# A change to a kernel

A Trainium2 kernel in raw Bass. Each change is traced through the code before it is run; then its result is given, and at the end why.

## The inputs

From the reference program:

~~~python
kernel_name = 'mk_macaron_d2_jaxref_r8_f25a0c'
~~~

The reference program's inputs, by name, type and shape:

~~~text
L0_attn_x: float32 [2, 1024, 128]
L0_attn_A_param: float32 [128]
L0_attn_B_vec: float32 [128]
L0_attn_C_vec: float32 [128]
L0_attn_D_vec: float32 [128]
L0_attn_W_proj: float32 [128, 128]
L0_attn_b_proj: float32 [128]
L0_attn_gamma: float32 [128]
L0_attn_beta: float32 [128]
L0_ffn_router_w: float32 [128, 16]
L0_ffn_router_b: float32 [16]
L0_ffn_gate_up_proj: float32 [16, 128, 256]
L0_ffn_gate_up_bias: float32 [16, 256]
L0_ffn_down_proj: float32 [16, 128, 128]
L0_ffn_down_bias: float32 [16, 128]
L1_attn_Wq: float32 [128, 128]
L1_attn_Wk: float32 [128, 128]
L1_attn_Wv: float32 [128, 128]
L1_attn_Wo: float32 [128, 128]
L1_attn_W_down_kv: float32 [128, 32]
L1_attn_W_up_k: float32 [32, 128]
L1_attn_W_up_v: float32 [32, 128]
L1_ffn_base_w: float32 [128, 128]
L1_ffn_base_b: float32 [128]
L1_ffn_gate_w: float32 [10, 128]
L1_ffn_lora_A: float32 [8, 16, 128]
L1_ffn_lora_B: float32 [8, 128, 16]
~~~

## The kernel

This version passes the check below. Parts that the changes do not touch are left out, as marked.

~~~python
import numpy as np
import concourse.bass as bass
from concourse import mybir
from contextlib import ExitStack
F32 = mybir.dt.float32
F32R = mybir.dt.float32r
ALU = mybir.AluOpType
ACT = mybir.ActivationFunctionType
AX = mybir.AxisListType
D = 128
NB, L = 2, 1024
T = NB * L
CH = 512
NC = T // CH
TPC = CH // 128
EPS = 1e-5
E0, TOP0 = 16, 4
E1, TOP1, TRUE1, RANK = 10, 2, 8, 16
LIMIT, ALPHA = 7.0, 1.702
GLU_AT_LIMIT = LIMIT / (1.0 + float(np.exp(-ALPHA * LIMIT)))
SENTINEL, TAKEN = 3.0e38, -3.0e38
LN_FFN0A, LN_SSM, LN_INNER, LN_FFN0B, LN_FFN1A, LN_ATTN, LN_FFN1B = range(7)
X_FFN0A, X_FFN0B, X_FFN1A, X_ATTN, X_FFN1B = range(5)
H, HD = 16, 8
LAT = 32
G4, HG = 4, 4
KB = L // 128
QC = L // CH
SCALE = float(np.float32(1.0) / (np.sqrt(np.float32(D)) + np.float32(1e-8)))
CLAMP = 1.0e4
# ... lines 31 to 36 stand in the diff
JOBS = 2 * NC * E0
UP_ON_ACT = (6, 24, 28, 38, 47, 59, 60, 70, 76, 86, 87, 92, 96, 104, 108)
BASE = {"in": (-14, -10, 2, 9), "ssm": (20, 34, 50, 66)}
STEPS = {
    "pe": {"in": {"take_in": 0, "t2": 4, "logits": 6, "scores": 10},
           "ssm": {"t1": 0, "t2": 4, "proj": 10, "inner_t1": 11, "inner_t2": 15, "b_t1": 20, "b_t2": 24, "logits": 30, "scores": 36}},
    "act": {"in": {"take_in": 0, "rows": 3, "hi": 5, "exp": 8, "out": 12},
           "ssm": {"rows": 3, "copy": 5, "gelu": 8, "inner_rows": 14, "scale": 16, "b_rows": 23, "hi": 25, "exp": 32, "out": 37}},
    "dve": {"in": {"stats": 0, "lo": 5, "pick": 6, "drop": 6, "total": 9, "share": 9},
           "ssm": {"stats": 0, "scan_in": 5, "scan": 6, "resid": 10, "inner_stats": 11, "b_stats": 20, "lo": 25, "pick": 30, "drop": 30, "total": 32, "share": 35}},
    "pool": {"in": {"norm": 1},
           "ssm": {"norm": 0, "y": 7, "gelu_lo": 9, "inner_norm": 12, "add": 16, "b_norm": 21}},
# ... lines 49 to 55 left out
FIRST_SLOT = min(BASE["in"])
LOOP_NORMS = [(BASE["in"][c], LN_FFN0A, c) for c in range(NC)] + \
             [(BASE["ssm"][c] + STEPS["dve"]["ssm"][name], n, c) for c in range(NC)
# ... lines 59 to 61 left out
STAGES = {
    "ffn1a": {"norm": 0, "t1": 0, "stats": 0, "rows": 1, "t2": 1, "hi": 2, "lo": 2, "logits": 2, "pick": 3,
              "drop": 3, "exp": 3, "total": 4, "share": 4, "scores": 4, "out": 5, "z": 5, "z_copy": 5, "zs": 5, "zs_hi": 6, "zs_lo": 6,
              "back": 6, "add": 7, "b_t1": 8, "b_stats": 8, "b_norm": 8, "b_rows": 9, "b_t2": 9, "b_hi": 10,
              "b_lo": 10},
    "ffn1b": {"norm": 0, "t1": 0, "stats": 0, "rows": 1, "t2": 1, "hi": 2, "lo": 2, "logits": 2, "pick": 3,
              "drop": 3, "exp": 3, "total": 4, "share": 4, "scores": 4, "out": 5, "z": 5, "z_copy": 5, "zs": 5, "zs_hi": 7, "zs_lo": 7,
              "back": 7, "add": 8, "turn": 9, "copy": 10},
}
ORDERS = {
    "ffn1a": {
        "pe": ["b_t1", "t1", "back", "z", "scores", "logits", "t2", "b_t2"],
        "act": ["zs_hi", "out", "z_copy", "hi", "rows", "exp", "b_hi", "b_rows"],
        "dve": ["add", "zs_lo", "total", "share", "pick", "drop", "lo", "zs", "stats", "b_lo", "b_stats"],
        "pool": ["b_norm", "norm"],
    },
    "ffn1b": {
        "pe": ["turn", "z", "back", "scores", "t1", "logits", "t2"],
        "act": ["copy", "zs_hi", "out", "hi", "rows", "exp", "z_copy"],
        "dve": ["add", "zs_lo", "total", "share", "pick", "drop", "lo", "zs", "stats"],
        "pool": ["norm"],
    },
}
def nth(group, c):
    return group * NC + c + 1
def norm_at(n, c):
    return NORMS.index((n, c))
def nth_hi(n, c):
# ... lines 90 to 95 stand in the diff
    ctx = ExitStack()
    with ctx:
        def sb(name, shape, dt=F32):
            return ctx.enter_context(nc.sbuf_tensor(name, shape, dt))
        def sem(name):
            return ctx.enter_context(nc.semaphore(name))
        x = sb("x", [D, T])
        x_tok = sb("x_tok", [128, T // 128, D])
# ... lines 104 to 112 left out
        early = sb("early", [128, 2, L])
        raw_s, pw = early[:, 0, :].rearrange("p (w d) -> p w d", d=D), early[:, 1, :]
# ... lines 115 to 122 left out
        sel0_all = sb("sel0", [128, E0, 128], F32R)
        sel0 = sel0_all[0:2 * E0]
        sel1 = sb("sel1", [2 * TRUE1, 128], F32R)
# ... lines 126 to 135 left out
        xt = sb("xt", [128, 2, TPC, D])
        logit = sb("logit", [128, 2, TPC, 20])
        logit1 = sb("logit1", [128, 2, TPC, 16])
        top8 = sb("top8", [128, 2, TPC, 8])
        taken = sb("taken", [128, 2, TPC, 20])
        shifted = sb("shifted", [128, 2, TPC, 16])
        expd = sb("expd", [128, 2, TPC, 16])
        picked = sb("picked", [128, 2, TPC, 16])
# ... lines 144 to 151 stand in the diff
        glu = sb("glu", [128, 2, CH])
        up = sb("up", [128, 2, CH])
        glu_s = sb("glu_s", [128, 2, CH])
        act = sb("act", [128, NACT, CH])
        act_parts = sb("act_parts", [128, 2 * NACT, CH], F32R)
        act_hi, act_lo = act_parts[:, 0:NACT, :], act_parts[:, NACT:2 * NACT, :]
        xn = raw_w[:, 0:2 * CH].rearrange("p (b t) -> p b t", b=2)
        xn_direct = raw_w[:, 2 * CH:4 * CH].rearrange("p (b t) -> p b t", b=2)
# ... lines 160 to 162 left out
        ssm_z = raw_w[:, 2 * T + 2 * CH:2 * T + 4 * CH].rearrange("p (b t) -> p b t", b=2)
        gelu = glu_s
        resid = sb("resid", [128, 2, CH])
        tmp = sb("tmp", [128, 2, CH])
        w_down = sb("w_down", [D, LAT])
        w_up = sb("w_up", [LAT, 2, D])
        gelu_parts = sb("gelu_parts", [128, 4, CH], F32R)
# ... lines 170 to 175 stand in the diff
        half_one = sb("half_one", [1, 1])
        w0_parts = [w[:].rearrange("p e w d -> p (e w d)").rearrange("p (n i t) -> p n i t", n=3, i=2)
                    for w in (w0_hi, w0_lo)]
        q_stack = [w0_parts[g // 2][:, g % 2] for g in range(G4)]
        k_stack = [w0_parts[0][:, 2], sel0_all[:].rearrange("p e m -> p (e m)").rearrange("p (i t) -> p i t", i=2),
                   w0_parts[1][:, 2], score_all[:].rearrange("p (i t) -> p i t", i=2)]
        q_hi = gelu_parts[:].rearrange("p (i c) t -> p i (c t)", i=2)
        q_lo = act_parts[:, 0:4, :].rearrange("p (i c) t -> p i (c t)", i=2)
        k_hi = early[:].bitcast(F32R)
# ... lines 185 to 188 left out
        def kv_f(c):
            return glu[:, c % 2, :]
# ... lines 191 to 194 left out
        def late_f(i):
            return glu[:, i % 2, :]
# ... lines 197 to 200 left out
        def squares(c):
            at = CH * (c % QC)
            return score_all[:, at:at + CH], score_all[:, L + at:L + at + CH]
# ... lines 204 to 214 left out
        gen_s, gen_pt, gen_decays = flat[:, 0:L], flat[:, L:2 * L], flat[:, 2 * L:4 * L - 128]
# ... lines 216 to 218 left out
        gen_decay = glu[:].rearrange("p a t -> p (a t)")
        gen_heads = tmp[:, 1, CH - HG * HD:]
        gen_unscale, gen_recip, gen_spare = gen_small[:, 0:1], gen_small[:, 1:2], gen_small[:, 2:3]
        bank = ctx.enter_context(nc.psum_tensor("bank", [128, 8, CH], F32))
        T1, T2, LG, ST = (0, 1), 2, 5, 7
        Z, EW, OUT1 = 6, 3, 4
        G, U, S, O = 0, 1, (2, 3), 4
        SIDE_T1, SIDE_T2, SIDE = 5, 6, 7
        names = """x_loaded0 x_loaded1 x_loaded2 x_loaded3
            squares_loaded half_scaled squares_hi_ready squares_ready w_loaded0 w_loaded1 w_loaded2 w_loaded3
            small_loaded out_stored
            ident_loaded consts_ready pads_ready x_ready x_in_ready x_ssm_ready tok_in t1_ready stats_step stats_ready eps_step
# ... lines 231 to 237 stand in the diff
            z_ready z_copied ew_ready zs_ready zs_hi_ready zs_lo_ready out1_ready fin_ready out_copied
            cast_loaded prep_loaded stack0_loaded stack1_loaded stack2_loaded stack3_loaded
            kv_ready q_ready q_sq_ready q_decayed k_decayed kv_copied lat_ready lat_copied k_ready v_ready k_sq_ready
            k_hi_ready k_lo_ready v_copied q_hi_ready q_lo_ready norms_ready maxes_ready tops_ready
            tops_row bound_step bound_ready sqrt_ready minus_c_ready flag_ready neg_ready
            q_raw k_raw group_done max_ready ao_ready ao_t_ready ao_hi_ready ao_lo_ready attn_out""".split()
        names += "scored fixed exped pv_done ot_copied ot_ready recip_ready normed".split()
# ... lines 245 to 256 left out
        def scores_bank(r):
            return SIDE if r < 2 else ST
        def side(engine, slot, chains, single={}):
            for name, at in SINGLE[engine].items():
                if at == slot:
                    single[name]()
            for chain in ("in", "ssm"):
                for c in range(NC):
                    for name, step in STEPS[engine][chain].items():
                        if BASE[chain][c] + step == slot:
                            chains[chain][name](c)
# ... lines 268 to 283 left out
            return u // (4 * KB) % G4, u // (2 * KB) % QC, i // 2 + i % 2 * (KB // 2), u % 2
        def fixes(u):
            g, qc, kb, hp = unit(u)
            return 2 * (CH // 128) * (u // (2 * KB)) + 2 * (kb % (CH // 128)) + hp + 1
        SLOTS = 4
        def stacks_in(g, b):
            return 16 * 2 * SLOTS * (b + (QC if g == 0 else 1))
        SMALL = [(raw_r[:, 0:E0], "router_w"), (raw_r[:, E0:E0 + E1], "gate_w"),
# ... lines 292 to 298 stand in the diff
            sp.dma_start(ident[:], io["ident"]).then_inc(s["ident_loaded"], 16)
            for c in range(NC):
                sp.dma_start(x_tok[:, TPC * c:TPC * (c + 1), :], x_rows[:, TPC * c:TPC * (c + 1), :])\
                  .then_inc(s[f"x_loaded{c}"], 16)
            per = E0 // 4
            raw = raw_w[:].rearrange("p (e w d) -> p e w d", e=E0, w=3)
            for g in range(4):
                es = slice(per * g, per * (g + 1))
                sp.dma_start(raw[:, es, 0:2, :], io["gate_up"][:, es]).then_inc(s[f"w_loaded{g}"], 16)
                sp.dma_start(raw[:, es, 2, :], io["down"][:, es]).then_inc(s[f"w_loaded{g}"], 16)
            sp.dma_start(raw_s, io["squares"]).then_inc(s["squares_loaded"], 16)
            for dst, name in LATER:
                sp.dma_start(dst, io[name]).then_inc(s["prep_loaded"], 16)
            def stack(g, to, part, slots, at):
                rows = slice(H * HD // G4 * g, H * HD // G4 * (g + 1))
# ... lines 314 to 320 stand in the diff
                sp.wait_ge(s["q_lo_ready"], 2 * c + 2)
                stack(0, q_stack[0], q_lo[:, :, place(c)], (2, 3), place(c))
                sp.wait_ge(s["k_hi_ready"], 2 * c + 2)
                stack(0, k_stack[0], k_hi[:, :, place(c)], (0, 2), place(c))
                sp.wait_ge(s["k_lo_ready"], 2 * c + 2)
                stack(0, k_stack[0], xn_parts[:, :, chunk(c)], (1, 3), place(c))
            def whole_stack(g, b):
                stack(g, q_stack[g], q_hi, (0, 1), slice(0, L))
                stack(g, q_stack[g], q_lo, (2, 3), slice(0, L))
                stack(g, k_stack[g], k_hi, (0, 2), slice(0, L))
                stack(g, k_stack[g], xn_parts[:, :, L * b:L * (b + 1)], (1, 3), slice(0, L))
            for g in range(1, G4):
                if g == G4 - 1:
                    sp.wait_ge(s["norms_ready"], NC)
                whole_stack(g, 0)
            for name in ("q_hi_ready", "q_lo_ready", "k_hi_ready", "k_lo_ready"):
                sp.wait_ge(s[name], 2 * NC)
            for g in range(G4):
                sp.wait_ge(s["group_done"], g + 1)
                whole_stack(g, 1)
            out_rows = io["out"].rearrange("(n p) d -> p n d", p=128)
            for c in range(NC):
                sp.wait_ge(s["out_copied"], c + 1)
                sp.dma_start(out_rows[:, TPC * c:TPC * (c + 1), :], x_tok[:, TPC * c:TPC * (c + 1), :])\
                  .then_inc(s["out_stored"], 16)
            sp.wait_ge(s["out_stored"], 16 * NC)
        @block.gpsimd
        def _(pool):
# ... lines 349 to 355 left out
            pool.memset(share_hl[:], 0.0)
            pool.memset(pw[:, 0:1], 1.0).then_inc(s["consts_ready"], 1)
            pool.wait_ge(s["pads_ready"], 1)
            for dst, name in ((sel0, "sel0"), (sel1, "sel1"), (same_head, "same_head")):
                pool.dma_start(dst[:], io[name]).then_inc(s["cast_loaded"], 16)
            def norm(n, c):
# ... lines 362 to 370 left out
                pool.tensor_scalar(minus_mean[:, k % 2, :], mean_var[:, k % 2, :, 0], -1.0, None, ALU.mult)\
# ... lines 372 to 374 left out
                pool.tensor_tensor(offset[:, k % 2, :], minus_mean[:, k % 2, :], rstd[:, k % 2, :], ALU.mult)\
                    .then_inc(s["offset_ready"], 1)
            def ssm_y_z(c):
                b = c % 2
                hi = L - 1 - c * CH % L
                back = pw[:, hi - CH + 1:hi + 1][:, ::-1]
                pool.wait_ge(s["scan_ready"], c + 1)
                pool.tensor_tensor(ssm_y[:, b, :], ssm_sum[:, b * CH:(b + 1) * CH], back, ALU.mult)\
# ... lines 383 to 404 left out
            def split_squares(half):
                at = slice(4 * half, 4 * (half + 1))
                pool.wait_ge(s["squares_hi_ready"], 1)
                pool.tensor_tensor(sq_lo[:, at, :], raw_s[:, at, :], sq_hi[:, at, :].bitcast(F32), ALU.subtract)\
                    .then_inc(s["squares_ready"], 1)
# ... lines 410 to 415 left out
            chains = {"in": {"norm": lambda c: norm(LN_FFN0A, c)},
                      "ssm": {"norm": lambda c: norm(LN_SSM, c), "y": ssm_y_z, "gelu_lo": ssm_lo,
# ... lines 418 to 423 left out
            for slot in range(FIRST_SLOT, JOBS):
                side("pool", slot, chains, single)
                if slot >= 0:
                    expert_lo(slot)
            skewed("ffn1a", "pool", {"norm": lambda c: norm(LN_FFN1A, c), "b_norm": lambda c: norm(LN_ATTN, c)})
            pool.wait_ge(s["bound_ready"], 1)
            pool.tensor_tensor(bound[:, :, 1], bound[:, :, 0], half_one[:, :].to_broadcast([1, NB]), ALU.pow)\
                .then_inc(s["sqrt_ready"], 1)
            def late_hi(i):
# ... lines 433 to 436 left out
                pool.tensor_scalar(part[:, side, place(c)], late_f(i), 1.0, None, ALU.mult).then_inc(s[done], 1)
# ... lines 438 to 443 left out
        def _(eng):
            for dst, name in SMALL:
                eng.dma_start(dst, io[name]).then_inc(s["small_loaded"], 16)
            def split_small():
                eng.wait_ge(s["small_loaded"], 16 * len(SMALL))
                eng.wait_ge(s["consts_ready"], 1)
                eng.activation(r_split[:, :, 0, :], raw_r[:].rearrange("p (r e) -> p r e", r=2), ACT.Copy)\
                   .then_inc(s["small_hi_ready"], 1)
                eng.activation(db_hi[:], raw_db[:], ACT.Copy).then_inc(s["small_hi_ready"], 1)
                eng.activation(ab[:, 0:1], vecs[:, 0:1], ACT.Exp, scale=-1.0).then_inc(s["small_hi_ready"], 1)
            def split_squares():
                eng.wait_ge(s["squares_loaded"], 16)
                eng.activation(raw_s[:, 1, :], raw_s[:, 1, :], ACT.Copy, scale=0.5).then_inc(s["half_scaled"], 1)
                eng.wait_ge(s["half_scaled"], 1)
                eng.activation(sq_hi[:], raw_s, ACT.Copy).then_inc(s["squares_hi_ready"], 1)
            def split_experts(g):
# ... lines 460 to 462 left out
                eng.activation(w0_hi[:, es], raw[:, es], ACT.Copy).then_inc(s["w0_hi_ready"], 1)
# ... lines 464 to 475 left out
            def take_in(c):
                eng.wait_ge(s["tok_in"], c + 1)
                eng.activation(x[:, chunk(c)], bank[:, SIDE_T1, :], ACT.Copy).then_inc(s["x_in_ready"], 1)
            def norm_hi(n, c):
# ... lines 480 to 482 left out
                if n == LN_SSM:
# ... lines 484 to 486 left out
                    eng.activation(xn_direct[:, c % 2, :], bank[:, t2_bank(n, c), :], ACT.Copy, scale=vecs[:, 3:4])
                eng.activation(dst, bank[:, t2_bank(n, c), :], ACT.Copy).then_inc(s["xn_hi_ready"], 1)
# ... lines 489 to 494 left out
            def router_exp(r, c):
                kr = r * NC + c
                eng.wait_ge(s["shift_ready"], kr + 1)
                ne = E0 if r < 2 else E1
                eng.activation(expd[:, kr % 2, :, 0:ne], shifted[:, kr % 2, :, 0:ne], ACT.Exp)\
                   .then_inc(s["exp_ready"], 1)
            def router_out(r, c):
# ... lines 502 to 515 stand in the diff
                    if j >= 2:
                        eng.wait_ge(s["act_ready"], j - 1)
                    eng.wait_ge(s["small_ready"], 1)
                    eng.activation(up[:, j % 2, :], bank[:, U, :], ACT.Identity,
                                   bias=b_up1[:, e:e + 1]).then_inc(s["up_ready"], 1)
            def expert_hi(j):
                eng.wait_ge(s["act_ready"], j + 1)
                if j >= NACT:
                    eng.wait_ge(s["down_done"], j - NACT + 1)
                eng.activation(act_hi[:, j % NACT, :], act[:, j % NACT, :], ACT.Copy).then_inc(s["hi_ready"], 1)
            def ssm_gelu(c):
# ... lines 527 to 533 left out
                eng.activation(gelu_hi[:, c % 2, :], gelu[:, c % 2, :], ACT.Copy).then_inc(s["gelu_hi_ready"], 1)
            def lora_z(r, c):
# ... lines 536 to 539 left out
                eng.activation(glu[:, k % 2, :], bank[:, Z, :], ACT.Copy).then_inc(s["z_copied"], 1)
            def lora_hi(r, c):
# ... lines 542 to 545 left out
                eng.activation(act_hi[:, k % 2, :], act[:, k % 2, :], ACT.Copy).then_inc(s["zs_hi_ready"], 1)
            def keys_values(c):
# ... lines 548 to 550 left out
                eng.activation(kv_f(c), bank[:, attn_banks(c)[1], :], ACT.Copy).then_inc(s["kv_copied"], 1)
# ... lines 552 to 559 left out
            def query_hi(c):
# ... lines 561 to 563 left out
                for i in range(2):
                    eng.activation(q_hi[:, i, place(c)], q_f[:, i, :], ACT.Copy).then_inc(s["q_hi_ready"], 1)
            def latents(c):
# ... lines 567 to 569 left out
                eng.activation(lat_f(c), bank[0:LAT, attn_banks(c)[2], :], ACT.Copy).then_inc(s["lat_copied"], 1)
# ... lines 571 to 573 left out
            def key_hi(c):
                if c == 0:
                    eng.wait_ge(s["y_ready"], NC)
                for i in range(2):
                    eng.wait_ge(s["k_decayed"], 2 * c + i + 1)
                    eng.activation(k_hi[:, i, place(c)], k_f[:, i, :], ACT.Copy).then_inc(s["k_hi_ready"], 1)
            def values_out(c):
                eng.wait_ge(s["v_ready"], c + 1)
                eng.activation(values[c // QC][:, TPC * (c % QC):TPC * (c % QC + 1), :, 0:HD],
                               bank[:, attn_banks(c)[1], :].rearrange("p (t h d) -> p t h d", t=TPC, h=H), ACT.Copy)\
# ... lines 584 to 624 left out
            def attn_heads(b):
                for c in range(QC * b, QC * (b + 1)):
                    eng.wait_ge(s["ao_t_ready"], c + 1)
                    eng.activation(xn_hi[:, chunk(c)], bank[:, heads_bank(c), :], ACT.Copy)\
                       .then_inc(s["ao_hi_ready"], 1)
            def attention():
                attn_rest()
                eng.wait_ge(s["neg_ready"], 1)
                eng.activation(minus_c[:], bank[:, BOUND, 0:NB], ACT.Copy).then_inc(s["minus_c_ready"], 1)
# ... lines 634 to 638 left out
                with eng.Else():
                    eng.dma_start(gen_decays, io["decay"]).then_inc(s["gen_table"], 16)
# ... lines 641 to 644 left out
            def attn_general(b):
                with eng.Fori(0, G4 * KB) as block_of_queries:
                    for j in range(HG):
# ... lines 648 to 652 left out
                        eng.activation(gen_pt, bank[:, 2:4, :].rearrange("p a q -> p (a q)"), ACT.Copy)\
# ... lines 654 to 659 left out
            def out_copy(c):
                eng.wait_ge(s["fin_ready"], c + 1)
                eng.activation(x_tok[:, TPC * c:TPC * (c + 1), :],
                               bank[:, T1[c % 2], :].rearrange("p (t d) -> p t d", d=D), ACT.Copy)\
                   .then_inc(s["out_copied"], 1)
            chains = {"in": {**routed_norm(LN_FFN0A, 0), "take_in": take_in},
                      "ssm": {**routed_norm(LN_FFN0B, 1), "rows": lambda c: norm_rows(LN_SSM, c),
# ... lines 667 to 672 left out
            for slot in range(FIRST_SLOT, JOBS + 1):
                if 0 <= slot < JOBS:
                    expert_glu(slot)
                if slot >= 1:
                    expert_hi(slot - 1)
                side("act", slot, chains, single)
# ... lines 679 to 683 left out
        def _(eng):
# ... lines 685 to 706 left out
            def router_pick(r, c):
                kr, b = r * NC + c, (r * NC + c) % 2
# ... lines 709 to 711 left out
                eng.wait_ge(s["logits_ready"], kr + 1)
                by_hi, by_lo = [bank[:, logits_bank(r), 0:TPC * 32].rearrange("p (t i e) -> p t i e", i=2, e=16)[:, :, i, 0:ne]
                                for i in range(2)]
                if moe:
                    eng.tensor_tensor(lg[:, b, :, 0:ne], by_lo, router_b[:, None, :].to_broadcast([128, TPC, E0]),
# ... lines 717 to 719 left out
                eng.wait_ge(s["logit_half"], kr + 1)
                eng.tensor_tensor(lg[:, b, :, 0:ne], lg[:, b, :, 0:ne], by_hi, ALU.add)\
                    .then_inc(s["logit_step"], 1)
                eng.wait_ge(s["logit_step"], kr + 1)
# ... lines 724 to 726 left out
            def router_drop(r, c):
                kr, b = r * NC + c, (r * NC + c) % 2
# ... lines 729 to 732 left out
                eng.wait_ge(s["top_step"], kr + 1)
# ... lines 734 to 737 left out
                eng.tensor_tensor(shifted[:, b, :, 0:ne], lg[:, b, :, 0:ne],
                                  top8[:, b, :, sent:sent + 1].to_broadcast([128, TPC, ne]), ALU.subtract)\
                    .then_inc(s["shift_ready"], 1)
            def router_total(r, c):
                kr, b = r * NC + c, (r * NC + c) % 2
                moe = r < 2
                ne = E0 if moe else TRUE1
                step = 3 * min(kr, 2 * NC) + 4 * max(kr - 2 * NC, 0)
                eng.wait_ge(s["exp_ready"], kr + 1)
                eng.wait_ge(s["taken_step"], kr + 1)
                eng.scalar_tensor_tensor(out=picked[:, b, :, 0:ne], in0=taken[:, b, :, 0:ne], scalar=TAKEN,
                                         in1=expd[:, b, :, 0:ne], op0=ALU.is_equal, op1=ALU.mult)\
# ... lines 750 to 762 left out
            def router_share(r, c):
                kr, b = r * NC + c, (r * NC + c) % 2
                moe = r < 2
                ne = E0 if moe else TRUE1
                eng.wait_ge(s["pick_step"], 3 * min(kr + 1, 2 * NC) + 4 * max(kr + 1 - 2 * NC, 0))
                if kr >= 2:
                    eng.wait_ge(s["score_psum_ready"], kr - 1)
                for dst in (share[:, b, :, 0:ne], share_hl[:, b, :, 0:ne].bitcast(F32R)):
                    ins = eng.scalar_tensor_tensor(out=dst, in0=picked[:, b, :, 0:ne],
                                                   scalar=0.5 if moe else 1.0,
                                                   in1=recip[:, b, :, None].to_broadcast([128, TPC, ne]),
                                                   op0=ALU.mult, op1=ALU.mult)
                ins.then_inc(s["share_step"], 1)
                eng.wait_ge(s["share_step"], kr + 1)
                eng.tensor_tensor(share_hl[:, b, :, ne:2 * ne].bitcast(F32R), share[:, b, :, 0:ne],
                                  share_hl[:, b, :, 0:ne], ALU.subtract).then_inc(s["share_ready"], 1)
# ... lines 779 to 784 left out
            def ssm_powers():
# ... lines 786 to 793 left out
                then(eng.tensor_tensor(ab[:, 3:4], vecs[:, 2:3], vecs[:, 1:2], ALU.mult))
                then(eng.tensor_scalar(ab[:, 4:5], vecs[:, 7:8], 0.5, None, ALU.mult))
                eng.tensor_tensor_scan(pw[:, 1:L], ab[:, 2:3].to_broadcast([128, L - 1]),
                                       zero1[:, 0:1].to_broadcast([128, L - 1]), 1.0, ALU.mult, ALU.add)\
# ... lines 798 to 804 left out
            def expert(j):
                e = j % E0
                if up_on_act(j):
                    eng.wait_ge(s["up_ready"], j + 1)
                    eng.tensor_scalar(up[:, j % 2, :], up[:, j % 2, :], 1.0 - LIMIT, None, ALU.max)\
                        .then_inc(s["up_clipped"], 1)
                else:
                    eng.wait_ge(s["u_ready"], j + 1)
# ... lines 813 to 821 stand in the diff
                if up_on_act(j):
                    eng.wait_ge(s["up_clipped"], UP_ON_ACT.index(j) + 1)
                if j >= NACT:
                    eng.wait_ge(s["lo_ready"], j - NACT + 1)
                eng.scalar_tensor_tensor(out=act[:, j % NACT, :], in0=up[:, j % 2, :], scalar=1.0 + LIMIT,
                                         in1=bank[:, S[j % 2], :], op0=ALU.min, op1=ALU.mult)\
                    .then_inc(s["act_ready"], 1)
            def add_out(p):
# ... lines 830 to 833 left out
            def ssm_scan_in(c):
                n = LN_SSM
                at = c * CH % L
# ... lines 837 to 839 left out
                eng.scalar_tensor_tensor(out=ssm_in[:, b * CH:(b + 1) * CH], in0=bank[:, t2_bank(n, c), :],
                                         scalar=ab[:, 3:4], in1=pw[:, at:at + CH], op0=ALU.mult, op1=ALU.mult)\
                    .then_inc(s["xn_ready"], 1)
            def ssm_scan(c):
                at = c * CH % L
# ... lines 845 to 848 left out
                first = 0.0 if at == 0 else ssm_sum[:, (1 - b) * CH + CH - 1:(1 - b) * CH + CH]
                eng.tensor_tensor_scan(ssm_sum[:, b * CH:(b + 1) * CH], ssm_in[:, b * CH:(b + 1) * CH],
                                       zero1[:, 0:1].to_broadcast([128, CH]), first, ALU.add, ALU.add)\
# ... lines 852 to 859 left out
            def lora_scaled(r, c):
# ... lines 861 to 865 left out
                eng.tensor_tensor(act[:, k % 2, :], glu[:, k % 2, :], bank[:, EW, :], ALU.mult)\
# ... lines 867 to 879 left out
                    .then_inc(s["x_ready"], 1)
            def routed_norm(n, r):
                return {"stats": lambda c: norm_stats(n, c), "lo": lambda c: norm_lo(n, c),
                        "pick": lambda c: router_pick(r, c), "drop": lambda c: router_drop(r, c),
                        "total": lambda c: router_total(r, c), "share": lambda c: router_share(r, c)}
            def lora(n, r):
                return {**routed_norm(n, r), "zs": lambda c: lora_scaled(r, c), "zs_lo": lambda c: lora_lo(r, c),
                        "add": lambda c: lora_out(r, c)}
# ... lines 888 to 894 stand in the diff
                        .then_inc(s["q_decayed"], 1)
            def query_lo(c):
                if c == 0:
                    eng.wait_ge(s["out1_ready"], NC)
                for i in range(2):
                    eng.wait_ge(s["q_hi_ready"], 2 * c + i + 1)
                    eng.tensor_tensor(q_lo[:, i, place(c)], q_f[:, i, :], q_hi[:, i, place(c)].bitcast(F32),
                                      ALU.subtract).then_inc(s["q_lo_ready"], 1)
            def key_decay(c):
                eng.wait_ge(s["k_sq_ready"], c + 1)
                for i in range(2):
                    eng.tensor_tensor(k_f[:, i, :], bank[:, attn_banks(c)[3], :], grow[:, i, place(c)], ALU.mult)\
# ... lines 907 to 943 left out
            def late_decay(i):
# ... lines 945 to 947 left out
                if i < 2 * QC:
                    eng.scalar_tensor_tensor(out=late_f(i), in0=raw_of(q_f, c), scalar=SCALE,
                                             in1=grow[:, 1 - side, place(c)], op0=ALU.mult, op1=ALU.mult)\
                        .then_inc(s["q_decayed"], 1)
                else:
                    eng.tensor_tensor(late_f(i), raw_of(k_f, c), grow[:, side, place(c)], ALU.mult)\
# ... lines 954 to 966 left out
            def attn_bound():
# ... lines 968 to 970 left out
                eng.tensor_tensor(tops[:, :, 2:3], tops[:, :, 0:1], tops[:, :, 1:2], ALU.mult)\
# ... lines 972 to 980 left out
            def attn_fast():
# ... lines 982 to 987 left out
                def normalize(n):
# ... lines 989 to 993 left out
                    at = KB * b + TPC * qc
                    place = x_tok[:, at:at + TPC, HG * HD * g:HG * HD * (g + 1)]
                    ins = eng.tensor_tensor(place.rearrange("p t (j d) -> p t j d", j=HG), rows[:, :, :, 0:HD],
                                            out_recip[:, :, :, None].to_broadcast([128, TPC, HG, HD]), ALU.mult)
                    ins.then_inc(s["normed"], 1)
                for u in range(NB * UNITS):
                    g, qc, kb, hp = unit(u)
                    if kb // (CH // 128) == qc:
                        i = kb % (CH // 128)
                        turned = fix[:, None, :].to_broadcast([128, 2, 128])
                        pair = bank[:, 2 * (u % 3):2 * (u % 3) + 2, 128 * i:128 * (i + 1)]
                        eng.wait_ge(s["scored"], u + 1)
                        eng.tensor_tensor(pair, pair, turned, ALU.mult)\
# ... lines 1007 to 1009 left out
                    i, at = (u - LATE_FIRST) // LATE_STEP, (u - LATE_FIRST) % LATE_STEP
                    if at == 0 and 1 <= i <= 4 * QC:
                        late_lo(i - 1)
                    if at == 0 and 0 <= i < 4 * QC:
# ... lines 1014 to 1021 left out
            def attn_general(b):
# ... lines 1023 to 1025 left out
                for g in range(G4):
                    with eng.Fori(0, KB) as qb:
                        eng.tensor_copy(gen_k, k_stack[g][:, 0, :].bitcast(F32))
                        eng.tensor_copy(gen_q, q_stack[g][:, 0, bass.ds(128 * qb, 128)].bitcast(F32))
                        eng.tensor_copy(gen_unscale, k_decay[:, 0, bass.ds(qb, 1)])
                        eng.tensor_copy(gen_decay, gen_decays[:, bass.ds(L - 128 - 128 * qb, L)])
                        eng.tensor_copy(gen_v, values[b][:, :, HG * g:HG * (g + 1), :])\
                            .then_inc(s["gen_staged"], 1)
                        for j in range(HG):
                            n = ((G4 * b + g) * KB + qb) * HG + j
                            eng.wait_ge(s["gen_scored"], n + 1)
                            eng.scalar_tensor_tensor(out=gen_s, in0=bank[:, 0:2, :].rearrange("p a q -> p (a q)"),
                                                     scalar=gen_unscale, in1=grow[:, 1, :],
                                                     op0=ALU.mult, op1=ALU.mult).then_inc(s["gen_unscaled"], 1)
# ... lines 1040 to 1043 left out
                            eng.tensor_tensor(gen_s, gen_s, gen_decay, ALU.mult)\
# ... lines 1045 to 1048 left out
                            eng.tensor_scalar(tops[:, b, 1:2], tops[:, b, 0:1], -1.0, None, ALU.mult)\
# ... lines 1050 to 1053 left out
                            eng.tensor_scalar(gen_heads[:, HD * j:HD * (j + 1)], bank[:, 4, 0:HD], gen_recip,
                                              None, ALU.mult).then_inc(s["gen_out"], 1)
# ... lines 1056 to 1089 left out
            eng.memset(sel0_all[:].bitcast(F32), 0.0)
            eng.memset(score_all[:].bitcast(F32), 0.0).then_inc(s["pads_ready"], 1)
            eng.wait_ge(s["consts_ready"], 1)
            chains = {"in": routed_norm(LN_FFN0A, 0),
                      "ssm": {**routed_norm(LN_FFN0B, 1), "stats": lambda c: norm_stats(LN_SSM, c),
# ... lines 1095 to 1099 left out
            for slot in range(FIRST_SLOT, JOBS + 2):
                if 0 <= slot < JOBS:
                    expert(slot)
                if slot > E0 and slot % E0 == 1:
                    add_out(slot // E0 - 1)
                side("dve", slot, chains, single)
# ... lines 1106 to 1110 left out
        def _(pe):
# ... lines 1112 to 1122 left out
            def norm_in(n, c, version):
# ... lines 1124 to 1128 left out
                else:
                    pe.wait_ge(s["x_ready"], nth(version, c))
# ... lines 1131 to 1151 left out
            def router_logits(r, n, c):
                kr = r * NC + c
# ... lines 1154 to 1156 left out
                if kr >= 1:
                    pe.wait_ge(s["logit_step"], kr)
                if r < 2:
                    side_free("logits", kr)
                for t in range(TPC):
                    at = slice(c * CH + 128 * t, c * CH + 128 * (t + 1))
                    out = bank[:, logits_bank(r), 32 * t:32 * (t + 1)]
                    pe.matmul(out, xn_hi[:, at], weights, start=True, stop=False)
                    last = pe.matmul(out, xn_lo[:, at], weights, start=False, stop=True)
# ... lines 1166 to 1172 stand in the diff
                if r < 2:
                    side_free("scores", kr)
                for t in range(TPC):
                    last = pe.transpose(bank[0:nr, scores_bank(r), 128 * t:128 * (t + 1)], share_hl[:, kr % 2, t, 0:nr], ident[:])
                last.then_inc(s["score_psum_ready"], 1)
            side_uses = sorted([(BASE["in"][c] + STEPS["pe"]["in"][name], c, name, c)
                                for c in range(NC) for name in ("logits", "scores")] +
                               [(BASE["ssm"][c] + STEPS["pe"]["ssm"][name], c, name, c if name == "proj" else NC + c)
                                for c in range(NC) for name in ("proj", "logits", "scores")])
            side_uses = [use[2:] for use in side_uses]
            side_read = {"logits": "logit_step", "scores": "score_ready", "proj": "resid_ready"}
            def side_free(name, i):
                at = side_uses.index((name, i))
                if at >= 1:
                    before, nth_before = side_uses[at - 1]
                    pe.wait_ge(s[side_read[before]], nth_before + 1)
            def expert_in(j):
                e, c, f = j % E0, j // E0 % NC, j // E0 // NC
                at = chunk(c)
# ... lines 1192 to 1196 left out
                    else:
                        pe.wait_ge(s["w0_lo_ready_late"], 3 * (e // 4 - 1))
                if j >= 1:
                    pe.wait_ge(s["glu_ready"], j)
                split_matmul(bank[:, G, :], w0_hi[:, e, 0, :], w0_lo[:, e, 0, :],
                             xn_hi[:, at], xn_lo[:, at], True, True).then_inc(s["g_ready"], 1)
                if j >= 1:
# ... lines 1204 to 1221 stand in the diff
                pe.matmul(out, w0_hi[:, e, 2, :], act_hi[:, slot, :], start=False, stop=False)
                pe.matmul(out, w0_lo[:, e, 2, :], act_hi[:, slot, :], start=False, stop=False)
                pe.wait_ge(s["lo_ready"], j + 1)
                last = pe.matmul(out, w0_hi[:, e, 2, :], act_lo[:, slot, :], start=False, stop=e == E0 - 1)
                last.then_inc(s["down_done"], 1)
            def ssm_proj(c):
                pe.wait_ge(s["squares_ready"], 2)
# ... lines 1229 to 1232 left out
            def lora_front(r, c):
                k = (r - 2) * NC + c
                at = chunk(c)
                if k >= 1:
                    pe.wait_ge(s["z_copied"], k)
                split_matmul(bank[:, Z, :], sq_hi[:, 2, :], sq_lo[:, 2, :], xn_hi[:, at], xn_lo[:, at],
# ... lines 1239 to 1241 left out
                pe.wait_ge(s["score_ready"], nth(r, c))
                pe.matmul(bank[:, EW, :], sel1[:], score_t[0:2 * TRUE1, at], start=True, stop=True)\
                  .then_inc(s["ew_ready"], 1)
            def lora_back(r, c):
                k = (r - 2) * NC + c
                at = chunk(c)
                if c >= 1:
                    pe.wait_ge(s["x_ready"], nth(X_FFN1A if r == 2 else X_FFN1B, c - 1))
                split_matmul(bank[:, OUT1, :], sq_hi[:, 1, :], sq_lo[:, 1, :], xn_hi[:, at], xn_lo[:, at],
# ... lines 1251 to 1254 left out
            def routed_norm(n, r, version):
                return {"t1": lambda c: norm_in(n, c, version), "t2": lambda c: norm_out(n, c),
                        "logits": lambda c: router_logits(r, n, c), "scores": lambda c: router_scores(r, c)}
# ... lines 1258 to 1260 left out
            def keys_values(c):
                at, out = chunk(c), bank[:, attn_banks(c)[1], :]
                pe.wait_ge(s["xn_ready"], nth_hi(LN_ATTN, c))
                if c == 0:
                    pe.wait_ge(s["x_ready"], nth(X_FFN1A, NC - 1))
# ... lines 1266 to 1268 left out
                    pe.wait_ge(s["v_copied"], c - 1)
                split_matmul(out, sq_hi[:, WK, :], sq_lo[:, WK, :], xn_hi[:, at], xn_lo[:, at], True, False)
                split_matmul(out, sq_hi[:, WV, :], sq_lo[:, WV, :], xn_hi[:, at], xn_lo[:, at], False, True)\
                    .then_inc(s["kv_ready"], 1)
            def queries(c):
                at = chunk(c)
                if c >= 2:
                    pe.wait_ge(s["maxes_ready"], c - 1)
# ... lines 1277 to 1283 stand in the diff
            def keys(c):
                pe.wait_ge(s["lat_copied"], c + 1)
                pe.matmul(bank[:, attn_banks(c)[3], :], w_up[:, 0, :], lat_f(c), start=True, stop=True)\
                  .then_inc(s["k_ready"], 1)
            def values_in(c):
                for t in range(TPC):
                    last = pe.matmul(bank[:, attn_banks(c)[1], 128 * t:128 * (t + 1)],
                                     lat_f(c)[:, 128 * t:128 * (t + 1)], w_up[:, 1, :], start=True, stop=True)
# ... lines 1292 to 1340 left out
            def attn_fast():
                def scores(u):
# ... lines 1343 to 1379 left out
                for t in range(steps + 2):
                    if t < steps:
                        scores(2 * t)
                    if t >= 2:
                        weigh(t - 2)
                    if t < steps:
                        scores(2 * t + 1)
# ... lines 1387 to 1436 left out
            chains = {"in": {**routed_norm(LN_FFN0A, 0, None), "take_in": take_in},
                      "ssm": {**routed_norm(LN_FFN0B, 1, None), "t1": lambda c: norm_in(LN_SSM, c, X_FFN0A),
# ... lines 1439 to 1443 left out
            for slot in range(FIRST_SLOT, JOBS + 2):
                if slot == 0:
                    pe.wait_ge(s["cast_loaded"], 48)
                    pe.wait_ge(s["pads_ready"], 1)
                if 0 <= slot < JOBS:
                    expert_in(slot)
                if slot >= 2:
                    expert_down(slot - 2)
                side("pe", slot, chains)
# ... lines 1453 to 1455 left out
            def turn_back(c):
                pe.wait_ge(s["x_ready"], nth(X_FFN1B, c))
                if c >= 2:
                    pe.wait_ge(s["out_copied"], c - 1)
                for t in range(TPC):
                    at = slice(c * CH + 128 * t, c * CH + 128 * (t + 1))
                    last = pe.transpose(bank[:, T1[c % 2], 128 * t:128 * (t + 1)], x[:, at], ident[:])
                last.then_inc(s["fin_ready"], 1)
            skewed("ffn1b", "pe", {**lora(LN_FFN1B, 3, X_ATTN), "turn": turn_back})
def position_tables():
    t = np.arange(L, dtype=np.float64)
    side = np.array([-1.0, 1.0])
    grow = np.exp(-DECAY * side[:, None] * (t - L // 2))
    p, q = np.arange(128)[:, None], np.arange(128)[None, :]
    row = np.arange(128)
    tables = {
        "grow": np.broadcast_to(grow[None], (128, 2, L)),
        "k_decay": grow.reshape(2, KB, 128).transpose(2, 0, 1),
        "fix": np.exp(-2 * DECAY * np.maximum(p - q, 0)),
        "decay": np.exp(-DECAY * np.abs(np.arange(128)[:, None] - (np.arange(2 * L - 128) - (L - 128))[None, :])),
# ... lines 1476 to 1478 left out
def kernel(**inputs):
# ... lines 1480 to 1486 left out
    host = {
# ... lines 1488 to 1498 left out
        "squares": np.stack([a["L0_attn_W_proj"].T, a["L1_ffn_base_w"].T,
                             a["L1_ffn_lora_A"].reshape(TRUE1 * RANK, D).T,
                             a["L1_ffn_lora_B"].transpose(0, 2, 1).reshape(TRUE1 * RANK, D),
# ... lines 1502 to 1508 left out
        "sel1": (np.arange(2 * TRUE1)[:, None] % TRUE1 == m128 // RANK).astype(np.float32),
    }
    nc = bacc.Bacc("TRN2", target_bir_lowering=False, num_devices=1)
    arrays, io = {}, {}
    for name, v in host.items():
        v = np.ascontiguousarray(v)
        arrays[f"in_{name}"] = v
        io[name] = nc.dram_tensor(f"in_{name}", v.shape, mybir.dt.from_np(v.dtype), kind="ExternalInput").ap()
    io["out"] = nc.dram_tensor("out_0", (T, D), F32, kind="ExternalOutput").ap()
    build(nc, io)
    result = run_bass_kernel_spmd(nc, [arrays], core_ids=[0])
    return result.results[0]["out_0"].reshape(NB, L, D)
~~~

## The check

Each version is built for the chip and then run in the instruction-level simulator with its race detector on. The run must end, and the outputs must be finite and agree with the reference within bounds. A version can fail by a data race, a semaphore race, a deadlock, NaN or inf, wrong values, a read of memory that it has not written, or a refusal by the build. The simulator fills memory that was never written with NaN and refuses most reads of bytes that still belong to an earlier tile.

## Change 1, to the kernel above

~~~diff
--- before.py
+++ after.py
@@ -31,6 +31,7 @@
 DECAY = 0.01 * 0.01
 VW = HD + 1
 NP = 4
+SPREAD_AHEAD = 5
 LATE_FIRST, LATE_STEP = 33, 8
 SAFE_BOUND = 40.0
 WQ, WK, WV, WO = 4, 5, 6, 7
@@ -90,6 +91,8 @@
     return sum(m != LN_INNER for m, _ in NORMS[:norm_at(n, c) + 1])
 def nth_t1(n, c):
     return norm_at(n, c) + 1 - NC
+def spread_by_pe(j):
+    return j < E0
 def up_on_act(j):
     return j in UP_ON_ACT
 def build(nc, io):
@@ -144,8 +147,8 @@
         denom = sb("denom", [128, 2, TPC])
         denom1 = sb("denom1", [128, 2, TPC])
         recip = sb("recip", [128, 2, TPC])
-        share = sb("share", [128, 2, TPC, 16])
-        share_hl = sb("share_hl", [128, 2, TPC, 2 * E0])
+        share_hl = sb("share_hl", [128, 2, TPC, 3 * E0])
+        share = share_hl[:, :, :, 2 * E0:3 * E0]
         score_all = sb("score_t", [128, T], F32R)
         score_t = score_all[0:2 * E0]
         NACT = 3
@@ -170,6 +173,10 @@
         gelu_hi, gelu_lo = gelu_parts[:, 0:2, :], gelu_parts[:, 2:4, :]
         same_head = sb("same_head", [128, 128], F32R)
         grow = sb("grow", [128, 2, L])
+        grow_parts = grow[:].rearrange("p i (h t) -> p (i h) t", t=CH)
+        spread = [grow_parts[:, 0, :], grow_parts[:, 1, :], grow_parts[:, 2, :], early[:, 0, 0:CH], early[:, 0, CH:L]]
+        score_f = grow_parts[2 * E0:3 * E0, 3, :]
+        scores_out = nc.dram_tensor("scores", (2, NC, E0, CH), F32, kind="Internal").ap()
         k_decay = sb("k_decay", [128, 2, KB])
         fix = sb("fix", [128, 128])
         minus_one = sb("minus_one", [1, 128])
@@ -231,7 +238,7 @@
             rstd_ready offset_ready normalized inner_scaled t2_ready xn_hi_ready xn_ready w0_hi_ready w0_lo_ready w0_lo_ready_late
             small_hi_ready small_ready prep_step ab_ready
             logits_ready logit_half logit_step top_step taken_step shift_ready exp_ready pick_step
-            share_step share_ready score_psum_ready score_ready
+            share_step share_ready score_psum_ready score_ready score_f_ready scores_stored spread0 spread1 spread2 spread3 spread4
             g_ready u_ready s_ready glu_ready up_ready glu_s_ready up_clipped act_ready hi_ready lo_ready
             down_done
             ssm_step scan_ready y_ready gelu_ready gelu_hi_ready gelu_lo_ready proj_ready resid_ready
@@ -292,7 +299,7 @@
                  (router_b[:], "router_b"), (raw_db[0:E0, :], "down_bias"), (raw_db[E0:2 * E0, :], "down_bias"),
                  (b_gate[:], "b_gate"), (b_up[:], "b_up"), (vecs[:], "vecs")]
         LATER = [(w_down[:], "w_down"), (w_up[:], "w_up"),
-                 (grow[:], "grow"), (k_decay[:], "k_decay"), (fix[:], "fix")]
+                 (k_decay[:], "k_decay"), (fix[:], "fix")]
         @block.sync
         def _(sp):
             x_rows = io["x"].rearrange("(n p) d -> p n d", p=128)
@@ -314,7 +321,28 @@
                 for slot in slots:
                     sp.dma_start(to[slot:128:SLOTS, :, at].bitcast(F32), part[rows].bitcast(F32))\
                       .then_inc(s[f"stack{g}_loaded"], 16)
+            def store_scores(r, c):
+                sp.wait_ge(s["score_f_ready"], r * NC + c)
+                sp.dma_start(scores_out[r, c], score_f).then_inc(s["scores_stored"], 16)
+            def spread_score(j):
+                e, c, f = j % E0, j // E0 % NC, j // E0 // NC
+                if e == 0:
+                    sp.wait_ge(s["scores_stored"], 16 * (f * NC + c))
+                if j == E0:
+                    sp.wait_ge(s["squares_ready"], 2)
+                if j >= E0 + len(spread):
+                    sp.wait_ge(s["glu_s_ready"], j - len(spread) + 1)
+                sp.dma_start(spread[j % len(spread)], scores_out[f, c, e][None, :].to_broadcast([128, CH]))\
+                  .then_inc(s[f"spread{j % len(spread)}"], 16)
+            for slot in range(FIRST_SLOT, JOBS):
+                for chain, r in (("in", 0), ("ssm", 1)):
+                    for c in range(NC):
+                        if BASE[chain][c] + STEPS["act"][chain]["out"] + 1 == slot and r * NC + c >= 1:
+                            store_scores(r, c)
+                if not spread_by_pe(slot + SPREAD_AHEAD) and slot + SPREAD_AHEAD < JOBS:
+                    spread_score(slot + SPREAD_AHEAD)
             sp.wait_ge(s["down_done"], JOBS)
+            sp.dma_start(grow[:], io["grow"]).then_inc(s["prep_loaded"], 16)
             for c in range(QC):
                 sp.wait_ge(s["q_hi_ready"], 2 * c + 2)
                 stack(0, q_stack[0], q_hi[:, :, place(c)], (0, 1), place(c))
@@ -502,14 +530,24 @@
                 kr = r * NC + c
                 nr = 2 * E0 if r < 2 else 2 * TRUE1
                 eng.wait_ge(s["score_psum_ready"], kr + 1)
+                if r < 2 and kr >= 1:
+                    if kr >= 2:
+                        eng.wait_ge(s["scores_stored"], 16 * (kr - 1))
+                    eng.activation(score_f, bank[nr:nr + E0, scores_bank(r), :], ACT.Copy)\
+                       .then_inc(s["score_f_ready"], 1)
                 eng.activation(score_t[0:nr, chunk(c)], bank[0:nr, scores_bank(r), :], ACT.Copy)\
                    .then_inc(s["score_ready"], 1)
             def expert_glu(j):
                 e = j % E0
                 eng.wait_ge(s["g_ready"], j + 1)
-                if j >= 2:
-                    eng.wait_ge(s["glu_s_ready"], j - 1)
-                eng.activation(glu[:, j % 2, :], bank[:, G, :], ACT.Gelu_apprx_sigmoid,
+                if spread_by_pe(j):
+                    if j >= 2:
+                        eng.wait_ge(s["glu_s_ready"], j - 1)
+                    out = glu[:, j % 2, :]
+                else:
+                    eng.wait_ge(s["act_ready"], j - 1)
+                    out = bank[:, S[j % 2], :]
+                eng.activation(out, bank[:, G, :], ACT.Gelu_apprx_sigmoid,
                                bias=b_gate[:, e:e + 1]).then_inc(s["glu_ready"], 1)
                 if up_on_act(j):
                     eng.wait_ge(s["u_ready"], j + 1)
@@ -813,9 +851,14 @@
                     eng.tensor_scalar(up[:, j % 2, :], bank[:, U, :], b_up1[:, e:e + 1], 1.0 - LIMIT,
                                       ALU.add, ALU.max).then_inc(s["up_ready"], 1)
                 eng.wait_ge(s["glu_ready"], j + 1)
-                eng.wait_ge(s["s_ready"], j + 1)
-                eng.scalar_tensor_tensor(out=bank[:, S[j % 2], :], in0=glu[:, j % 2, :], scalar=GLU_AT_LIMIT,
-                                         in1=bank[:, S[j % 2], :], op0=ALU.min, op1=ALU.mult)\
+                if spread_by_pe(j):
+                    eng.wait_ge(s["s_ready"], j + 1)
+                    gated, weight = glu[:, j % 2, :], bank[:, S[j % 2], :]
+                else:
+                    eng.wait_ge(s[f"spread{j % len(spread)}"], 16 * ((j - E0) // len(spread) + 1))
+                    gated, weight = bank[:, S[j % 2], :], spread[j % len(spread)]
+                eng.scalar_tensor_tensor(out=bank[:, S[j % 2], :], in0=gated, scalar=GLU_AT_LIMIT,
+                                         in1=weight, op0=ALU.min, op1=ALU.mult)\
                     .then_inc(s["glu_s_ready"], 1)
                 eng.wait_ge(s["glu_s_ready"], j + 1)
                 eng.wait_ge(s["up_ready"], j + 1)
@@ -888,7 +931,7 @@
             def query_decay(c):
                 eng.wait_ge(s["q_ready"], c + 1)
                 if c == 0:
-                    eng.wait_ge(s["prep_loaded"], 16 * len(LATER))
+                    eng.wait_ge(s["prep_loaded"], 16 * (len(LATER) + 1))
                 for i in range(2):
                     eng.scalar_tensor_tensor(out=q_f[:, i, :], in0=bank[:, attn_banks(c)[0], :], scalar=SCALE,
                                              in1=grow[:, 1 - i, place(c)], op0=ALU.mult, op1=ALU.mult)\
@@ -1166,7 +1209,7 @@
                 last.then_inc(s["logits_ready"], 1)
             def router_scores(r, c):
                 kr = r * NC + c
-                nr = 2 * E0 if r < 2 else 2 * TRUE1
+                nr = 3 * E0 if r < 2 else 2 * TRUE1
                 pe.wait_ge(s["share_ready"], kr + 1)
                 if kr >= 1:
                     pe.wait_ge(s["score_ready"], kr)
@@ -1204,18 +1247,20 @@
                     pe.wait_ge(s["up_ready"], j)
                 split_matmul(bank[:, U, :], w0_hi[:, e, 1, :], w0_lo[:, e, 1, :],
                              xn_hi[:, at], xn_lo[:, at], True, True).then_inc(s["u_ready"], 1)
-                if j >= 2:
-                    pe.wait_ge(s["act_ready"], j - 1)
-                if e == 0:
-                    pe.wait_ge(s["score_ready"], nth(f, c))
-                pe.matmul(bank[:, S[j % 2], :], sel0_all[:, e, :], score_all[:, at], start=True, stop=True)\
-                  .then_inc(s["s_ready"], 1)
+                if spread_by_pe(j):
+                    if j >= 2:
+                        pe.wait_ge(s["act_ready"], j - 1)
+                    if e == 0:
+                        pe.wait_ge(s["score_ready"], nth(f, c))
+                    pe.matmul(bank[:, S[j % 2], :], sel0_all[:, e, :], score_all[:, at], start=True, stop=True)\
+                      .then_inc(s["s_ready"], 1)
             def expert_down(j):
                 e, c, slot = j % E0, j // E0 % NC, j % NACT
                 out = bank[:, O, :]
                 if e == 0:
                     if j >= E0:
                         pe.wait_ge(s["x_ready"], j // E0)
+                    pe.wait_ge(s["score_ready"], j // E0 + 1)
                     pe.matmul(out, db_hi[:], score_t[:, chunk(c)], start=True, stop=False)
                     pe.matmul(out, db_lo[:], score_t[:, chunk(c)], start=False, stop=False)
                 pe.wait_ge(s["hi_ready"], j + 1)
@@ -1277,7 +1322,7 @@
                 split_matmul(bank[:, attn_banks(c)[0], :], sq_hi[:, WQ, :], sq_lo[:, WQ, :], xn_hi[:, at], xn_lo[:, at],
                              True, True).then_inc(s["q_ready"], 1)
             def latents(c):
-                pe.wait_ge(s["prep_loaded"], 16 * len(LATER))
+                pe.wait_ge(s["prep_loaded"], 16 * (len(LATER) + 1))
                 pe.wait_ge(s["kv_copied"], c + 1)
                 pe.matmul(bank[0:LAT, attn_banks(c)[2], :], w_down[:], kv_f(c), start=True, stop=True)\
                   .then_inc(s["lat_ready"], 1)
~~~

### Trace

1. The diff, in order.
- `SPREAD_AHEAD = 5` and `spread_by_pe(j)` (true for j < 16).
- `share` becomes columns 32:48 of a `share_hl` widened from 32 to 48 columns.
- New views: `spread[0..2]` on `grow` parts 0-2, `spread[3..4]` on the halves of `early[:, 0, :]`, and `score_f` on `grow` part 3, partitions 32:48. DRAM tensor `scores_out` is added.
- Semaphores `score_f_ready`, `scores_stored` and `spread0..4`.
- `grow` leaves `LATER` (5 entries to 4).
- SP gains `store_scores`, `spread_score`, a slot loop, and the `grow` load after `down_done`.
- ACT: `router_out` also copies `score_f`; `expert_glu` writes PSUM bank S for j >= 16.
- DVE: `expert` swaps its operands for j >= 16.
- `prep_loaded` is awaited at 16*(4+1).
- PE: 48-row transposes for r < 2, S matmul only for j < 16, and a `score_ready` wait in `expert_down`.

2. Space and `share`. The old `share` was 2*4*16 floats; `share_hl` grows by the same 2*4*16, so the net is zero. PE now also reads the share columns. Could DVE overwrite them too early? `router_share` waits `score_psum_ready >= kr-1`, so transposes of kr-2, which used the same half, are done. PE waits `share_ready >= kr+1`, incremented by the last DVE instruction of the share step, behind both writes. For r < 2 all 48 columns are written: hi at 0:16, lo at 16:32, plain at 32:48. For r >= 2 only 0:16 is transposed. Closed.

3. Transpose and copy. The output is `bank[0:48, 7, ...]`. ACT reads `bank[32:48]` into partitions 32:48 of `score_f`, the same quadrant start, then `bank[0:32]` into `score_t`. Only the second copy increments `score_ready`, which frees the bank for PE. ACT is strict FIFO by the Trainium skill's TensorE page, so the second copy's completion covers the first one's read. Closed.

4. `score_f` handshake. ACT writes it for kr = 1..7, so the kr-th router makes `score_f_ready` equal kr. `store_scores` waits for exactly `r * NC + c`. Before rewriting at kr, ACT waits `scores_stored >= 16*(kr-1)`, which means all earlier stores. Store kr+1 cannot be in flight with store kr, because `score_f_ready` kr+1 follows 16*kr. The warning about DMAs sharing one semaphore is therefore met. `spread_score` at e = 0 waits 16*(f*NC+c): j=16 waits 16, j=64 waits 64, j=112 waits 112. Each waits for its own store and all before it. Later e of the same group follow on SP's queue.

5. Loop positions on SP. Stores fall at BASE + out + 1: kr1 at 3, kr2 at 15, kr3 at 22, kr4 at 58, kr5 at 72, kr6 at 88, kr7 at 104. Group heads are issued at j-5: j=16 at 11, 32 at 27, 48 at 43, 64 at 59, 80 at 75, 96 at 91, 112 at 107. Every store precedes its group; the tightest is kr4, at 58 before 59. Spreads 16..127 are all issued, the last at slot 122.

6. Can SP and ACT block each other? At SP slot 58 the store waits for ACT's slot-57 `out`. SP has already issued spreads up to 62, so experts 57..62 can proceed. ACT's `out` at 57 needs PE `scores` at 56 and DVE `share` at 55, none of which needs spread 63. For kr3, ACT at slot 21 waits `scores_stored >= 32`; that store is at SP slot 15, behind spreads 16..19, which have no `glu_s_ready` wait. No cycle.

7. Spread buffers. j=16..20 use indices 1,2,3,4,0; DVE awaits 16*((j-16)//5+1) = 16. j=21 uses index 1 and awaits 32. SP, before j=21, waits `glu_s_ready >= 17`, so expert 16 has read buffer 1. Last trip: j=127, index 2, waits `glu_s_ready >= 123`, so expert 122 is done; DVE awaits 16*23, and uses 17,22,...,127 number 23. One semaphore per buffer, one DMA in flight on each.

8. First occupancy. `grow` is no longer loaded before the loop, so parts 0-3 are free. `early[:, 0, :]` holds `raw_s`; SP at j=16 waits `squares_ready >= 2`, which both Pool halves give after `squares_hi_ready`, itself after ACT's read. No overwrite there. Does this wait close a cycle? Pool's `expert_lo(16)` needs expert 16, which needs spread 16, which needs both halves split. The halves must therefore stand no later than about slot 16 on Pool, with ACT's part similarly early. The `SINGLE` table is among the left-out lines, so this is not shown; `ssm_proj` first needs the squares at slot 30. It stays a residual risk.

9. End of the `spread` and `score_f` lives. `grow` is loaded after `down_done >= 128`, hence after every `expert` read. The last store was awaited by SP itself at j=112. `early` becomes `k_hi` only in `key_hi`, after `k_decayed`, which DVE gives after its expert loop. `grow` readers: `query_decay` waits 80, the total of five DMAs, and later DVE reads follow it in the queue. PE `latents` also waits 80. Any other waiter on `prep_loaded` is not visible.

10. Bank S. ACT writes `bank[:, S[j % 2], :]` after `act_ready >= j-1`, meaning expert j-2 has finished with that bank. For j=16 that is `act_ready >= 15`: expert 14 is done, and it had awaited PE's matmul. DVE then works on the other S bank while ACT writes this one. DVE starts after `glu_ready >= j+1`. Its operands are in0 PSUM and in1 SBUF, only one PSUM input, with a 4-byte output. PE next writes banks 2 and 3 after the loop, behind `expert_down(127)`, which waits `lo_ready >= 128`. No collision is found.

11. Does ACT's stricter wait deadlock? `glu(j)` needs expert j-2, which needs `glu(j-2)`, DVE sides up to slot j-3 and `lo_ready >= j-4` (job j-5, whose hi copy is at ACT slot j-4). DVE sides at j-3 need ACT sides at or before j-3. PE's `expert_in(j)` needs `glu_ready` j, from slot j-1. All point backwards.

12. Waits removed with the S matmul. G stays guarded by `glu_ready` and U by `up_ready`. The lost `score_ready` wait at e = 0 served the bias matmul too; `expert_down` now holds `score_ready >= j // E0 + 1`: job 16 waits 2, job 64 waits 5, job 112 waits 8. ACT `out` for kr4 is at slot 57 and PE's use is at 66, so this wait also points backwards. `score_t` chunk 0 is rewritten at kr4 only after the chunk's own first-round sums, which follow its bias matmul.

13. Values. Row 32+e of the transpose is the unsplit share, including the 0.5 factor, as hi + lo had given through `sel0`. `scores_out[f, c, e]` matches e, c and f of `expert`. Clipping at `GLU_AT_LIMIT` still applies to the gelu, still in in0. The broadcast source repeats one DRAM row; a source may repeat, and the destination has 128 partitions.

14. Forecast. No fault was found in the printed lines. The riskiest new access is the spread DMA over `early[:, 0, :]`, closed against overwriting by `sp.wait_ge(s["squares_ready"], 2)` and against reuse by the `glu_s_ready` wait. The remaining doubts are the unseen slot of the squares split (a deadlock if late) and any unseen `prep_loaded` wait. A pass is expected.

Verdict before the run: it passes the check (chance of passing: 80 in 100).

### Result

The version passed the check. It also gave the right result on a Trainium2 chip.

## Why change 1 passed

A near version failed with a semaphore race:

~~~text
SemaphoreRace: DVE (I-3603) waits for semaphore $153 spread_loaded >= 16, which can be met by SP (I-74) (incremented it to 16) and also by SP (I-80) (incremented it to 80): on hardware the wait may pass after either.
~~~

From that version to this one:

~~~diff
--- before.py
+++ after.py
@@ -239,5 +239,5 @@
             small_hi_ready small_ready prep_step ab_ready
             logits_ready logit_half logit_step top_step taken_step shift_ready exp_ready pick_step
-            share_step share_ready score_psum_ready score_ready score_f_ready scores_stored spread_loaded
+            share_step share_ready score_psum_ready score_ready score_f_ready scores_stored spread0 spread1 spread2 spread3 spread4
             g_ready u_ready s_ready glu_ready up_ready glu_s_ready up_clipped act_ready hi_ready lo_ready
             down_done
@@ -334,5 +334,5 @@
                     sp.wait_ge(s["glu_s_ready"], j - len(spread) + 1)
                 sp.dma_start(spread[j % len(spread)], scores_out[f, c, e][None, :].to_broadcast([128, CH]))\
-                  .then_inc(s["spread_loaded"], 16)
+                  .then_inc(s[f"spread{j % len(spread)}"], 16)
             for slot in range(FIRST_SLOT, JOBS):
                 for chain, r in (("in", 0), ("ssm", 1)):
@@ -856,5 +856,5 @@
                     gated, weight = glu[:, j % 2, :], bank[:, S[j % 2], :]
                 else:
-                    eng.wait_ge(s["spread_loaded"], 16 * (j - E0 + 1))
+                    eng.wait_ge(s[f"spread{j % len(spread)}"], 16 * ((j - E0) // len(spread) + 1))
                     gated, weight = bank[:, S[j % 2], :], spread[j % len(spread)]
                 eng.scalar_tensor_tensor(out=bank[:, S[j % 2], :], in0=gated, scalar=GLU_AT_LIMIT,
~~~

The weakest place is the handshake on the prefetched score rows. SP issues j = 16..20 with no `glu_s_ready` wait, so five DMAs can be in flight at once.

In the near version all five incremented `spread_loaded`. The DVE's first wait, `16 * (j - E0 + 1)`, is 16 at j = 16. The message says that I-74, taking the count to 16, and I-80, taking it to 80, could each meet that wait. 80 is five increments of 16, so the pair is likely the loads for j = 16 and j = 20.

The rule comes from the message, and the Trainium skill's DMA page agrees: DMAs in flight that share a semaphore can fill each other's count, so each in-flight slot that is awaited by itself needs its own.

Here `.then_inc(s[f"spread{j % len(spread)}"], 16)` gives each buffer its own semaphore, and DVE awaits `16 * ((j - E0) // len(spread) + 1)`. Reuse is ordered by `sp.wait_ge(s["glu_s_ready"], j - len(spread) + 1)`. Load 21 on `spread1` waits for 17, so expert 16 has already passed its wait for 16. Only one load is ever in flight per semaphore.

`scores_stored` stays shared, but its stores never overlap, because `score_f` is rewritten only after the earlier store has landed.

The trace in hindsight. The forecast was right. Step 7 decided it: "One semaphore per buffer, one DMA in flight on each" is exactly the property the near version lacked. Its counts hold on recount: j = 127 uses index 2, SP waits 123, DVE awaits 16*23. Step 4 made the same check for `scores_stored`.

Step 8 left the slot of the squares split open, since the `SINGLE` table is left out; the pass shows that no deadlock arises there. Step 9's open doubt about another `prep_loaded` waiter is settled too, as the run ended with right values. Step 10's "PE next writes banks 2 and 3 after the loop" rested partly on `t2_bank`, whose lines are left out. Step 14 ranked the `early` overwrite as riskiest, whereas the near run broke on the semaphore.

To carry over. When a change prefetches through several buffers by DMA and awaits each load by itself, check that each buffer has its own semaphore and that a buffer's next load is issued only after the consumer has passed its wait on the previous one and has finished reading the buffer.
